# A change to a kernel

A Trainium2 kernel in raw Bass. Each change is traced through the code before it is run; then its result is given, and at the end why.

## The inputs

From the reference program:

~~~python
kernel_name = 'mk_gps_d1_gnn_r8_5b1157'
~~~

The reference program's inputs, by name, type and shape:

~~~text
x: float32 [1250, 768]
src: int32 [40000]
dst: int32 [40000]
edge_type_3: int32 [40000]
L0_gnn_W1: float32 [3, 768, 768]
L0_gnn_q1: float32 [768, 4]
L0_gnn_k1: float32 [768, 4]
L0_gnn_b1: float32 [768]
L0_gnn_W2: float32 [3, 768, 768]
L0_gnn_q2: float32 [768, 1]
L0_gnn_k2: float32 [768, 1]
L0_gnn_b2: float32 [768]
L0_mix_W_qkv: float32 [768, 2304]
L0_mix_b_qkv: float32 [2304]
L0_mix_W_out: float32 [768, 768]
L0_mix_b_out: float32 [768]
L0_ffn_weight_t: int8 [768, 768]
L0_ffn_bias: float32 [768]
~~~

## The kernel

This version passes the check below. Parts that the changes do not touch are left out, as marked.

~~~python
from contextlib import ExitStack
import concourse.bass as bass
from concourse import mybir
F32 = mybir.dt.float32
F16 = mybir.dt.float16
BF16 = mybir.dt.bfloat16
I32 = mybir.dt.int32
I8 = mybir.dt.int8
U16 = mybir.dt.uint16
ALU = mybir.AluOpType
ACT = mybir.ActivationFunctionType
AX = mybir.AxisListType
# ... lines 13 to 15 left out
D = 768
E = 40000
R = 3
H = 4
HD = D // H
# ... lines 21 to 28 left out
DB = 3 * WD
NDB = ND // DB
# ... lines 31 to 33 left out
CW = 384
XH = HD + 1
# ... lines 36 to 39 left out
PARTS = ((4, NDB), (0, 4))
BLOCKS = [b for b0, b1 in PARTS for b in range(b0, b1)]
# ... lines 42 to 58 left out
PM = 3 * K6
# ... lines 60 to 76 left out
def build(nc, x, src, dst, et, W1, q1, k1, b1, W2, q2, k2, b2, Wqkv, bqkv, Wo, bo, wf, bf, W1t, W2t, out):
    ctx = ExitStack()
    with ctx:
# ... lines 80 to 130 left out
        wst = [place(f"wst{j}", [P, K6, CW], F32, 30720 + 9216 * j) for j in range(2)]
        w_hi = [place(f"w_hi{j}", [P, K6, CW], F16, 49152 + 4608 * j) for j in range(2)]
        w_lo = [place(f"w_lo{j}", [P, K6, CW], F16, 58368 + 4608 * j) for j in range(2)]
# ... lines 134 to 213 left out
        he = place("he", [P, NDB, HD + 1], F32, 53760)
        he_z = place("he_z", [P, NDB, 1], F32, 201792)
        he_m = place("he_m", [P, NDB, HD], F32, 61536)
        he_e = place("he_e", [P, NDB, HD], F32, 194112)
# ... lines 218 to 251 left out
        xr_d = scratch("xr_d", (H, R, NB, P, HD), F32)
# ... lines 253 to 282 left out
        w_in = [sem(f"w_in{j}") for j in range(2)]
        w_hi_done = sem("w_hi_done")
        w_lo_done = sem("w_lo_done")
# ... lines 286 to 359 left out
        hm_step = sem("hm_step")
        hx_step = sem("hx_step")
        hf_done = sem("hf_done")
# ... lines 363 to 395 left out
        def weights_free(eng, c):
            if c < C_Q:
                eng.wait_ge(g_done, NB * (c + 1))
            elif c < C_O:
                eng.wait_ge(q_done, 3 * NRG * (c - C_Q + 1))
            else:
                eng.wait_ge(g_done, NB * (c - 1))
# ... lines 403 to 427 left out
        C_Q, C_O, C_X = 4, 6, 8
        C_2 = C_X + 2 * R
        def loads_to(c):
            return sum(K6 if C_X <= c1 < C_2 or c1 >= C_2 + 2 else 1 for c1 in range(c % 2, c + 1, 2))
        def parts_to(c):
            return c + 1 + 2 * max(0, c - C_2 - 1)
        def weights_piece(sp, m, k):
            if k == 0:
                sp.wait_ge(w_hi_done, C_X + m - 1)
                sp.wait_ge(w_lo_done, C_X + m - 1)
            sp.dma_start(wst[m % 2][:, k, :], CH[C_X + m][:, k, :]).then_inc(w_in[m % 2], 16)
# ... lines 439 to 450 left out
        def load_head(sp, g):
            sp.dma_start(xrh[g % 2][:, :, :, 0:HD].rearrange("p r b n -> p (r b) n"),
                         xr_d[g].rearrange("r b p n -> p (r b) n")).then_inc(xrh_in[g % 2], 16)
        def load_piece(sp, r, a):
            sp.dma_start(xrh[0][:, r, a * NB // 2:(a + 1) * NB // 2, 0:HD],
# ... lines 456 to 458 left out
        def bank_of(h, b):
            return b // 2 + (5 if b < PARTS[1][1] and h % 2 else 0)
        def store_h(sp, h, parts=(0, 1)):
            for q in parts:
                b0, b1 = PARTS[q]
                sp.wait_ge(hf_done, 2 * h + q + 1)
                sp.dma_start(h_d[b0 * DB:b1 * DB, h * HD:(h + 1) * HD].rearrange("(b p) n -> p b n", p=DB), he_m[0:DB, b0:b1, :]).then_inc(h_st, 16)
# ... lines 466 to 490 left out
        def _(sp):
            for p in range(NB // 2 - 1):
                sp.dma_start(X[:, 2 * p:2 * p + 2, :], x[2 * p * P:(2 * p + 2) * P, :].rearrange("(b p) d -> p b d", p=P)).then_inc(x_in[p], 16)
                if p == 0:
                    sp.dma_start(kbias[:, :], bqkv[D:3 * D].rearrange("(p c) -> p c", c=2 * K6)).then_inc(ob_io, 16)
                    sp.dma_start(wst[0][:, :, :], CH[0]).then_inc(w_in[0], 16)
# ... lines 497 to 508 left out
            def chunk_load(c):
                if c >= 2:
                    sp.wait_ge(w_hi_done, c - 1)
                    sp.wait_ge(w_lo_done, c - 1)
                sp.dma_start(wst[c % 2][:, :, :], CH[c]).then_inc(w_in[c % 2], 16)
# ... lines 514 to 631 left out
            sp.dma_start(b1_bc[:, :], b1.unsqueeze(0).to_broadcast([P, D])).then_inc(b1_in, 16)
# ... lines 633 to 657 left out
            load_h(sp, 1, HD)
            sp.wait_ge(mm_done, H * R * NB + 2)
            for m in range(2):
                sp.dma_start(wst[m][:, :, :], CH2[m]).then_inc(w_in[m], 16)
# ... lines 662 to 669 left out
            def weights_piece2(m, k):
                sp.dma_start(wst[m % 2][:, ds(k, 1), :], CH2[m][:, ds(k, 1), :]).then_inc(w_in[m % 2], 16)
            for m in range(2 * R):
                if m + 2 < 2 * R:
                    sp.wait_ge(w_hi_done, parts_to(C_2 + m))
                    sp.wait_ge(w_lo_done, parts_to(C_2 + m))
# ... lines 676 to 736 left out
        def _(pool):
# ... lines 738 to 772 left out
            def rstd_part(j, n, mean_var, out, rows=P, factor=1.0):
                pool.wait_ge(mv_done, n + 1)
                if factor == 1.0:
                    pool.tensor_tensor(vare[0:rows, j, :], mean_var[0:rows, 1:2], cst[0:rows, 0:1], ALU.add).then_inc(vare_done, 1)
                else:
                    pool.tensor_scalar(vare[0:rows, j, :], mean_var[0:rows, 1:2], 1e-5, factor ** -2, ALU.add, ALU.mult).then_inc(vare_done, 1)
                pool.wait_ge(vare_done, n + 1)
                pool.tensor_tensor(out[0:rows, :], vare[0:rows, j, :], cst[0:rows, 1:2], ALU.pow).then_inc(rstd_done, 1)
            def bias_parts():
# ... lines 782 to 785 left out
                pool.tensor_tensor(kres[:, :], kbias[:, :], ksplit[:, 0, :], ALU.subtract).then_inc(ob_step, 1)
# ... lines 787 to 789 left out
                pool.tensor_tensor(kbias[:, :], kres[:, :], ksplit[:, 1, :], ALU.subtract).then_inc(ob_step, 1)
# ... lines 791 to 793 left out
            for n in range(NB):
# ... lines 795 to 798 left out
                pool.tensor_tensor(nmr[:, j, :], cst[:, 4:5], mv[:, j, 0:1], ALU.subtract).then_inc(nmr_done, 1)
# ... lines 800 to 803 left out
            def codes_of(w):
# ... lines 805 to 807 left out
                with pool.Fori(0, count) as jj:
# ... lines 809 to 811 left out
                    for u in range(2):
# ... lines 813 to 815 left out
                        pool.tensor_tensor(cw[0:ET, ds(o, 1), TT * u:TT * u + TT].rearrange("p o n -> p (o n)"), codeT[0:ET, ds(t, TT)],
                                           neg_w[0:ET, ds(2 * w + u, 1)].to_broadcast([ET, TT]), ALU.add)
# ... lines 818 to 830 left out
            pool.tensor_tensor(qk[:, :, 1, :].rearrange("p k (t h) -> p k t h", t=2), qkn[:, :, :, :], qk[:, :, 0, :].rearrange("p k (t h) -> p k t h", t=2), ALU.subtract).then_inc(qk_ready, 1)
            pool.tensor_tensor(qk2[:, :, 1, :], qkn2[:, :, :], qk2[:, :, 0, :], ALU.subtract).then_inc(qk_ready, 1)
            pool.wait_ge(bias_in, 64)
            pool.tensor_tensor(ocol[:, :], ocol[:, :], o2col[:, :], ALU.add).then_inc(ob_step, 1)
            pool.tensor_tensor(bq1[:, :], bq_col[:, :], ones[:, 0:K6], ALU.add)
            pool.tensor_tensor(nbq[:, :], cst[:, 4:4 + K6], bq_col[:, :], ALU.subtract).then_inc(bq_done, 1)
            pool.memset(one3[:, :], 1.0)
            pool.wait_ge(ob_step, 6)
            pool.tensor_copy(osplit[:, 0, :], ocol[:, :]).then_inc(ob_step, 1)
            pool.wait_ge(ob_step, 7)
            pool.tensor_tensor(o2col[:, :], ocol[:, :], osplit[:, 0, :], ALU.subtract).then_inc(ob_step, 1)
            pool.wait_ge(ob_step, 8)
            pool.tensor_copy(osplit[:, 1, :], o2col[:, :]).then_inc(ob_step, 1)
            pool.wait_ge(ob_step, 9)
            pool.tensor_tensor(ocol[:, :], o2col[:, :], osplit[:, 1, :], ALU.subtract).then_inc(ob_step, 1)
            pool.wait_ge(ob_step, 10)
            pool.tensor_copy(osplit[:, 2, :], ocol[:, :]).then_inc(ob_step, 1)
            pool.tensor_copy(bsplit[:, 0, :], bcol[:, :]).then_inc(bf_step, 1)
            pool.wait_ge(bf_step, 1)
            pool.tensor_tensor(bres[:, :], bcol[:, :], bsplit[:, 0, :], ALU.subtract).then_inc(bf_step, 1)
            pool.wait_ge(bf_step, 2)
            pool.tensor_copy(bsplit[:, 1, :], bres[:, :]).then_inc(bf_step, 1)
            pool.wait_ge(bf_step, 3)
            pool.tensor_tensor(bcol[:, :], bres[:, :], bsplit[:, 1, :], ALU.subtract).then_inc(bf_step, 1)
            pool.wait_ge(bf_step, 4)
            pool.tensor_copy(bsplit[:, 2, :], bcol[:, :]).then_inc(bf_step, 1)
            with pool.Fori(W_V + 8, NWP) as w:
                codes_of(w)
            pool.wait_ge(ct_ev, NWP + 1)
            pool.memset(sel[:, :, :, :, :], 0.0).then_inc(sel_done, 1)
            pool.wait_ge(sel_done, 1)
            for h in range(H):
                for u in range(WU):
                    last = pool.affine_select(out=sel[:, h, u, :, :], in_=sel[:, h, u, :, :], compare_op=ALU.not_equal, fill=1.0, base=-(R * H + h),
                                              pattern=[[-H, R], [0, WN]], channel_multiplier=1)
            last.then_inc(sel_done, 1)
            for j in range(4):
                pool.wait_ge(oa_out[j], 16 * (2 * NB // 4))
            for j in range(2):
                pool.wait_ge(mb_out[j], 16 * NW // 2)
            pool.wait_ge(mk_step, H * NW)
            pool.wait_ge(mt_tr, NW)
            pool.wait_ge(g_done, 11 * NB)
            for j in range(2):
                pool.memset(pf[j][:, ND:ND + 4], 0.0)
            pool.memset(xrh[0][:, :, :, HD:HD + 1].rearrange("p r b o -> p (r b) o"), 1.0).then_inc(one_done, 1)
            pool.wait_ge(g_done, 12 * NB)
            pool.memset(xrh[1][:, :, :, HD:HD + 1].rearrange("p r b o -> p (r b) o"), 1.0).then_inc(one_done, 1)
# ... lines 879 to 884 stand in the diff
                pool.memset(ph2[j][:, GW:GW + 4], 0.0)
                pool.memset(pl2[j][:, GW:GW + 4], 0.0).then_inc(one_done, 1)
            def p_low(g, r, ss):
                for j in range(2):
                    n = H * R * NB + (g * R + r) * NB + 2 * ss + j
                    pool.wait_ge(phi_done, n - U2 + 1)
                    pool.wait_ge(mm_done, n + 1)
                    pool.tensor_tensor(pl2[j][:, 0:GW], p2[j][:, :], ph2[j][:, 0:GW], ALU.subtract).then_inc(plo_done, 1)
            p_low(0, 0, 0)
            pool.wait_ge(g_done, 18 * NB)
            for r in range(1, R):
                pool.memset(x2[r][:, :, 2 * D:2 * D + 1], 1.0).then_inc(one_done, 1)
            for g in range(NG):
                for r in range(R):
                    if g < NG - 1 or r == 0:
                        with pool.Fori(1 if g == 0 and r == 0 else 0, NB // 2) as ss:
                            p_low(g, r, ss)
                    else:
                        for ss in range(NB // 2):
                            p_low(g, r, ss)
                            for b in stats_of(r, ss):
                                rstd_part(b % 2, NB + b, fmv[:, b, :], frstd[:, b, :], DB, 50.0)
            for b in range(NDB - 2, NDB):
                rstd_part(b % 2, NB + b, fmv[:, b, :], frstd[:, b, :], DB, 50.0)
        @block.scalar
        def _(act):
            def w_hi_part(c):
                act.wait_ge(w_in[c % 2], 16 * loads_to(c))
                if c >= 2:
                    weights_free(act, c - 2)
                act.activation(w_hi[c % 2][:, :, :], wst[c % 2][:, :, :], ACT.Copy).then_inc(w_hi_done, 1)
            def normalise(p):
                for n in (2 * p, 2 * p + 1):
                    act.wait_ge(nmr_done, 2 * n + 2)
                    act.activation(xn[n % 2][:, :], X[:, n, :], ACT.Identity, bias=nmr[:, n % 4, :], scale=rstd[:, n % 4, :]).then_inc(ln_done, 1)
            def high_parts(p):
                for j in range(2):
                    for hf in range(2):
                        i = 2 * p + j
                        act.wait_ge(tr_done, 2 * i + hf + 1)
                        act.activation(xt_hi[:, 3 * hf:3 * hf + 3, i * P:(i + 1) * P],
                                       ps[:, 2 * j + hf, 0:3 * P].rearrange("p (k n) -> p k n", k=3), ACT.Copy).then_inc(th_done, 1)
            act.sem_inc(ct_ev, 1)
            act.sem_inc(ct_out[0], 16)
            act.sem_inc(ct_out[1], 16)
# ... lines 930 to 933 left out
            def keys(n, bank, j):
                act.activation(ev_m[j][:, :], ps[:, bank, 0:CW], ACT.Relu, scale=-1.0).then_inc(kv_m, 1)
# ... lines 936 to 944 left out
            w_hi_part(0)
# ... lines 946 to 950 left out
            w_hi_part(1)
# ... lines 952 to 963 left out
            w_hi_part(2)
# ... lines 965 to 971 left out
            w_hi_part(3)
# ... lines 973 to 975 left out
            for c in range(2):
# ... lines 977 to 982 left out
                w_hi_part(c + 4)
# ... lines 984 to 993 left out
            def exponential(n):
# ... lines 995 to 998 left out
                act.activation(q_m[g][:, :], ps[:, g, 0:RG], ACT.Relu, bias=nbq[:, q:q + 1], scale=-1.0).then_inc(q_mm, 1)
# ... lines 1000 to 1002 left out
            for h in range(NHQ):
# ... lines 1004 to 1009 left out
                if h == NHQ // 2:
                    w_hi_part(C_O)
# ... lines 1012 to 1014 left out
            w_hi_part(C_O + 1)
# ... lines 1016 to 1028 left out
            for g, (b0, b1) in enumerate(ROWS):
                act.wait_ge(kr_done, g + 1)
                act.activation(kq[:, b0 * P:b1 * P], ps[0:2 * R * H, g, 0:(b1 - b0) * P], ACT.Copy).then_inc(kr_out, 1)
# ... lines 1032 to 1042 left out
            def xr_part(n):
                if n % NB == 0 and n == 2 * NB:
                    act.wait_ge(g_free, 6 * NB + 2)
                if n >= 2 * NB:
                    act.wait_ge(ev_out[n % 2], 16 * ((n - 2 * NB) // 2) + 16)
                    act.wait_ge(g_done, 4 * NB + n + 1)
                    act.activation(ev[n % 2][:, :], ps[:, 6 + n % 2, 0:CW], ACT.Copy).then_inc(g_free, 1)
                if n % NB == NB - 1 and n // NB + 2 < 2 * R + 2:
                    w_hi_part(C_O + n // NB + 2)
            def mask(w):
                if w >= 2:
                    act.wait_ge(mt_tr, w - 1)
                if w >= CT_EARLY:
                    k = w - CT_EARLY
                    act.wait_ge(ct_in[2 + k % 2], 16 * (k // 2 + 1))
                else:
                    act.wait_ge(ct_in[min(w, 1)], 16 * (min(w, 1) + 1))
                act.activation(mt[w % 2][:, :, :].rearrange("p a (u k) -> p u a k", u=WU),
                               CT[:, WU * w:WU * w + WU, :, :, :].rearrange("p u a r d -> p u a (r d)"),
                               ACT.Relu, bias=cst[:, 3:4], scale=BIG).then_inc(mt_done, 1)
            def mask_out(w):
                o = 1024 * mask_bank(w)
                act.wait_ge(mt_tr, w + 1)
                if w >= 2:
                    act.wait_ge(mk_step, H * (w - 1))
                    act.wait_ge(mb_out[w % 2], 16 * (w // 2))
                act.activation(mb[w % 2][0:WK, :], psb[0:WK, o:o + ND], ACT.Copy).then_inc(mb_done, 1)
            mask(0)
            node_values(2)
            mask_out(0)
            mask(1)
            node_values(3)
            for w in range(NW):
                if w >= 1:
                    mask_out(w)
                    if w + 1 < NW:
                        mask(w + 1)
                for n in products_of(w):
                    xr_part(n)
            for n in range(S1 // PM, NE):
                xr_part(n)
                j = n - (NE - 6)
                if j == 0:
                    act.wait_ge(qb_in[0], 16)
                    act.wait_ge(w_lo_done, C_2)
                if 0 <= j < 2:
                    act.activation(tb[j][:, :], qbc[0][:, 1, :], ACT.Exp, bias=kcol_leak[:, j, 0:1]).then_inc(y_exp, 1)
# ... lines 1090 to 1106 stand in the diff
                for q, (b0, b1) in enumerate(PARTS):
                    act.wait_ge(mm_done, (h + 1) * R * NB + (2 if h < H - 1 else q + 1))
                    bank = bank_of(h, b0)
                    act.activation(he[0:DB, b0:b1, :].rearrange("p (a b) n -> p a (b n)", b=2), ps[0:DB, bank:bank + (b1 - b0) // 2, 0:2 * (HD + 1)],
                                   ACT.Copy).then_inc(he_done, 1)
            def pair(i, ss, sums_of=None):
                a, n = i % R * H + i // R, i * NB + 2 * ss
                for j in range(2):
                    act.wait_ge(v_step, n + j + 1)
                    act.activation(tb[j][:, :], qbc[i % 2][:, 1, :], ACT.Exp, bias=sub(kcol_leak, 2 * ss + j)[:, a:a + 1]).then_inc(y_exp, 1)
                if sums_of is not None:
                    head_sums(sums_of)
                for j in range(2):
                    act.wait_ge(p_done, n + j + 1)
                    act.activation(vb[j][:, :], qbc[i % 2][:, 0, :], ACT.Exp, bias=sub(kcol, 2 * ss + j)[:, R * H + a:R * H + a + 1]).then_inc(x_done, 1)
            for h in range(H):
                for r in range(R):
                    i = h * R + r
                    act.wait_ge(qb_in[i % 2], 16 * (i // 2 + 1))
                    if h >= 1 and r == 0:
                        pair(i, 0)
                        pair(i, 1, h - 1)
                        with act.Fori(2, NB // 2) as ss:
                            pair(i, ss)
# ... lines 1131 to 1138 stand in the diff
            head_sums(H - 1)
            def ht_hi(hf, k0, k1):
                for k in range(k0, k1):
                    b, n = BLOCKS[k], hf * NDB + k
                    act.wait_ge(tr_done, 2 * NB + n + 1)
# ... lines 1144 to 1154 stand in the diff
            act.wait_ge(kc_free, 2)
            act.activation(kcol_leak[:, :, 0:R], kcol[:, :, R:2 * R], ACT.Copy, scale=0.2).then_inc(kl_done, 1)
            w_hi_part(C_2 + 1)
            def x2_hi(m, ii):
                for j in range(2):
                    n = (2 * R + m) * NB + 2 * ii + j
                    act.wait_ge(ev_out[j], 16 * ((2 * R + m) * NB // 2 + ii) + 16)
                    act.wait_ge(g_done, 6 * NB + n + 1)
                    act.activation(ev2[j][:, 1, :], ps[:, 6 + j, 0:CW], ACT.Copy).then_inc(xr_hi, 1)
            def exp_v(g, r, ss):
                n = U2 + (g * R + r) * NB + 2 * ss
                for j in range(2):
                    act.wait_ge(v_step, V2_0 + 2 * (n - U2 + j) + 2)
                    act.activation(v2[j][:, :], v2[j][:, :], ACT.Exp).then_inc(x_done, 1)
            def p_hi(g, r, ss):
                n = U2 + (g * R + r) * NB + 2 * ss
                for j in range(2):
                    act.wait_ge(p_done, n + j + 3)
                    act.wait_ge(mm_done, n + j + 1)
                    act.activation(ph2[j][:, 0:GW], p2[j][:, :], ACT.Copy).then_inc(phi_done, 1)
            for m in range(2 * R):
                c = C_2 + m + 1
                if 1 <= m < 2 * R - 1:
                    with act.Fori(0, 3) as ii:
                        x2_hi(m, ii)
                        act.wait_ge(w_in[c % 2], 16 * loads_to(c))
                        weights_free(act, c - 2)
                        act.activation(w_hi[c % 2][:, ds(2 * ii, 2), :], wst[c % 2][:, ds(2 * ii, 2), :], ACT.Copy).then_inc(w_hi_done, 1)
                    with act.Fori(3, NB // 2) as ii:
                        x2_hi(m, ii)
                else:
                    with act.Fori(0, NB // 2 - 1) as ii:
                        x2_hi(m, ii)
                    if m == 2 * R - 1:
                        exp_v(0, 0, 0)
                    x2_hi(m, NB // 2 - 1)
            p_hi(0, 0, 0)
            def exponentials2(g, r, ss):
                exp_v(g, r, ss)
                p_hi(g, r, ss)
            def transposed(b):
                act.wait_ge(f_tr, b + 1)
                if b >= 2:
                    act.wait_ge(f_mm, b - 1)
                act.activation(fqt[b % 2][:, :, 0:DB], ps16[:, b % 2 if b >= 2 else 6 + b, 0:K6 * DB].rearrange("p (k n) -> p k n", k=K6), ACT.Identity,
                               bias=cst[:, 4 + K6:5 + K6]).then_inc(f_cp, 1)
            def quantised(b):
                act.wait_ge(f_step, 2 * b + 2)
                act.activation(fq[b][0:DB, :], fn[b % 2][0:DB, :], ACT.Relu, bias=cst[0:DB, 2:3]).then_inc(fq_done, 1)
            for g in range(NG):
# ... lines 1205 to 1226 left out
        def _(dve):
# ... lines 1228 to 1232 left out
            def tables(k):
                if k == 0:
# ... lines 1235 to 1238 left out
                    dve.scalar_tensor_tensor(e_key[:, 0:2, :], e_flt[:, 0:2, 1, :], 3.0, e_flt[:, 0:2, 2, :], ALU.mult, ALU.add)
                    dve.scalar_tensor_tensor(e_key[0:rest, 2, :], e_flt[0:rest, 2, 1, :], 3.0, e_flt[0:rest, 2, 2, :], ALU.mult, ALU.add).then_inc(e_step, 1)
# ... lines 1241 to 1251 left out
                elif k == 1:
                    for rows, c in edges:
                        last = dve.tensor_scalar(e_blk[0:rows, c, :], e_flt[0:rows, c, 0, :], 1.0 / P, -(P - 1) / (2.0 * P), ALU.mult, ALU.add)
                    last.then_inc(blk_done, 1)
                    dve.wait_ge(blk_done, 1)
                    for rows, c in edges:
                        last = dve.tensor_scalar(e_blk[0:rows, c, :], e_blk[0:rows, c, :], MAGIC, None, ALU.add)
                    last.then_inc(blk_done, 1)
                    dve.wait_ge(blk_done, 2)
                    for rows, c in edges:
                        last = dve.tensor_scalar(e_blk[0:rows, c, :], e_blk[0:rows, c, :], MAGIC, float(A_STEP), ALU.subtract, ALU.mult)
                    last.then_inc(blk_done, 1)
                    dve.wait_ge(blk_done, 3)
                    for rows, c in edges:
                        dve.tensor_tensor(e_code[0:rows, c, :], e_blk[0:rows, c, :], e_key[0:rows, c, :], ALU.add)
                        last = dve.scalar_tensor_tensor(e_lo[0:rows, c, :], e_blk[0:rows, c, :], -float(P) / A_STEP, e_flt[0:rows, c, 0, :], ALU.mult, ALU.add)
# ... lines 1268 to 1270 left out
                elif k == 2:
# ... lines 1272 to 1276 left out
                elif k == 3:
# ... lines 1278 to 1283 left out
                    dve.scalar_tensor_tensor(srow[:, 0, :], ovl[:, :], -1000.0, tix[:, 1, :], ALU.mult, ALU.add)
# ... lines 1285 to 1288 left out
                elif k == 4:
# ... lines 1290 to 1292 left out
                    dve.tensor_tensor(tab[:, 5:6], tab[:, 4:5], tab[:, 0:1], ALU.subtract).then_inc(e_base, 1)
                    dve.wait_ge(e_base, 2)
                    dve.tensor_scalar(tab[:, 6:7], tab[:, 5:6], 1.0, float(TT // 2), ALU.max, ALU.add).then_inc(e_base, 1)
                    dve.wait_ge(e_base, 3)
                    dve.tensor_scalar(tab[:, 7:8], tab[:, 6:7], 1.0 / TT, MAGIC, ALU.mult, ALU.add).then_inc(e_base, 1)
                    dve.wait_ge(e_base, 4)
                    dve.tensor_scalar(tab[:, 1:2], tab[:, 7:8], MAGIC, 0.5, ALU.subtract, ALU.subtract).then_inc(e_row, 1)
                elif k == 5:
# ... lines 1301 to 1311 left out
            def lo_half(i, j, hf):
                dve.wait_ge(th_done, 2 * i + hf + 1)
                dve.tensor_tensor(xt_lo[:, 3 * hf:3 * hf + 3, ds(i * P, P)],
                                  ps[:, 2 * j + hf, 0:3 * P].rearrange("p (k n) -> p k n", k=3),
                                  xt_hi[:, 3 * hf:3 * hf + 3, ds(i * P, P)], ALU.subtract).then_inc(tl_done, 1)
# ... lines 1317 to 1341 left out
            def w_lo_part(c):
                dve.wait_ge(w_hi_done, c + 1)
                dve.wait_ge(w_lo_done, c)
                if c >= 2:
                    weights_free(dve, c - 2)
                dve.tensor_tensor(w_lo[c % 2][:, :, :], wst[c % 2][:, :, :], w_hi[c % 2][:, :, :], ALU.subtract).then_inc(w_lo_done, 1)
            def count_part(w):
                one_hots(*window(dve, w))
            def k_part(c, n, bank, j, k_block):
                dve.wait_ge(kv_e, n + 1)
                dve.scalar_tensor_tensor(k_block[:, c * CW:(c + 1) * CW], ps[:, bank, 0:CW], 0.0, ev_m[j][:, :], ALU.max, ALU.add).then_inc(kv_out, 1)
# ... lines 1353 to 1357 left out
            w_lo_part(0)
# ... lines 1359 to 1376 left out
            w_lo_part(1)
# ... lines 1378 to 1385 left out
            for i0, i1 in ((0, 1), (1, NB // 2)):
# ... lines 1387 to 1391 left out
                if i0 == 0:
                    w_lo_part(2)
            for c in range(2):
                for i0, i1 in ((0, 1), (1, NB // 2)):
# ... lines 1396 to 1399 left out
                    if i0 == 0:
                        w_lo_part(3 + c)
# ... lines 1402 to 1413 left out
            def wt_low(t, k):
                dve.wait_ge(wt_hi_done, t + 1)
                dve.scalar_tensor_tensor(wt_lo[k][:, :], wt[k][:, :], SPLIT, wt_hi[k][:, :], ALU.mult, ALU.subtract).then_inc(wt_lo_done, 1)
            def query_out(n):
                g, q = n % NRG, n // NRG
                dve.wait_ge(q_ee, n + 1)
                dve.scalar_tensor_tensor(QF[:, q, g * RG:(g + 1) * RG], ps[:, g, 0:RG], bq1[:, q:q + 1], q_m[g][:, :],
                                         ALU.add, ALU.max).then_inc(q_out, 1)
            dve.wait_ge(bq_done, 1)
            for h in range(NHQ):
# ... lines 1424 to 1432 left out
                if h == 1:
                    w_lo_part(5)
# ... lines 1435 to 1454 left out
            for i in range(NB):
                if i + 1 < NB:
                    normalised(i + 1)
                for hf in range(2):
                    dve.wait_ge(y_hi, 2 * i + hf + 1)
                    dve.tensor_tensor(yt_lo[:, 3 * hf:3 * hf + 3, i * P:(i + 1) * P], ps[:, 2 + hf, 0:3 * P].rearrange("p (k n) -> p k n", k=3),
                                      yt_hi[:, 3 * hf:3 * hf + 3, i * P:(i + 1) * P], ALU.subtract).then_inc(y_lo, 1)
                if i == 0:
                    dve.wait_ge(wqk_step, 2)
                    dve.scalar_tensor_tensor(wqk_f[:, :, :], ps[:, 4, 0:K6 * 4 * R * H].rearrange("p (k s n) -> p k s n", k=K6, s=2)[:, :, 0, :], SPLIT ** -2,
                                             wqk_s[:, :, :], ALU.mult, ALU.add).then_inc(wqk_step, 1)
                    dve.scalar_tensor_tensor(wqk2_f[:, :, :], ps[:, 5, 0:K6 * 4 * R].rearrange("p (k s n) -> p k s n", k=K6, s=2)[:, :, 0, :], SPLIT ** -2,
                                             wqk2_s[:, :, :], ALU.mult, ALU.add).then_inc(wqk_step, 1)
                if i == 1:
                    dve.wait_ge(wqk_step, 6)
                    dve.tensor_tensor(wqk_lo[:, :, :], wqk_f[:, :, :], wqk_hi[:, :, :], ALU.subtract).then_inc(wqk_step, 1)
                    dve.tensor_tensor(wqk2_lo[:, :, :], wqk2_f[:, :, :], wqk2_hi[:, :, :], ALU.subtract).then_inc(wqk_step, 1)
                if i == NB - 2:
                    w_lo_part(C_O)
            dve.wait_ge(kc_done, 1)
            dve.tensor_copy(kcol[:, :, :], ps[:, 4, 0:NB * 2 * R * H].rearrange("p (i n) -> p i n", i=NB)).then_inc(kc_free, 1)
            def o_out(n):
                dve.wait_ge(oa_in[n % 4], 16 * (n // 4 + 1))
                dve.wait_ge(g_done, 4 * NB + n + 1)
                dve.tensor_tensor(oa[n % 4][:, :], ps[:, 6 + n % 2, 0:CW], oa[n % 4][:, :], ALU.add).then_inc(g_free, 1)
            o_out(0)
            w_lo_part(C_O + 1)
            for n in range(1, PRE - 1):
                o_out(n)
            for w in range(NW):
# ... lines 1485 to 1487 left out
                for k, h in enumerate(range(H - 1, -1, -1)):
# ... lines 1489 to 1496 left out
                    dve.tensor_tensor_reduce(out=tt_junk[k][0:WK, :], in0=kbc[0:WK, h, :], in1=mb[w % 2][0:WK, :], scale=1.0, scalar=2 * BIG,
                                             op0=ALU.subtract, op1=ALU.max, accum_out=mkt[0:WK, h, w:w + 1]).then_inc(mk_step, 1)
                if w in LO_AT:
                    w_lo_part(C_X + LO_AT.index(w))
            def softmax_tables(t0, nh, tr_count, q_sem, q_count, mr, qr, al, al2, mx, mx2, tq):
                dve.wait_ge(t_tr, tr_count)
                dve.tensor_copy(mr[0:NW, :, :], ps[0:NW, 0, 0:nh * WK].rearrange("p (h k) -> p h k", h=nh)).then_inc(t_step, 1)
                dve.wait_ge(q_sem, q_count)
                dve.wait_ge(t_step, t0 + 1)
                qv = qr[0:NW, :, :].rearrange("p (r h) d -> p r h d", r=R)
                for r in range(R):
                    dve.tensor_tensor(al[0:NW, r, :, :].rearrange("p h (u d) -> p h u d", u=WU),
                                      mr[0:NW, :, :].rearrange("p h (u r d) -> p h u r d", u=WU, r=R)[:, :, :, r, :],
                                      qv[:, r, :, :].rearrange("p h (u d) -> p h u d", u=WU), ALU.add).then_inc(t_step, 1)
                dve.wait_ge(t_step, t0 + 4)
                flat = al[0:NW, :, :, :].rearrange("p a b c -> p (a b c)")
                dve.scalar_tensor_tensor(al2[0:NW, :, :, :].rearrange("p a b c -> p (a b c)"), flat, 0.2, flat, ALU.mult, ALU.max).then_inc(t_step, 1)
                dve.wait_ge(t_step, t0 + 5)
                dve.tensor_tensor(mx[0:NW, :, :], al2[0:NW, 0, :, :], al2[0:NW, 1, :, :], ALU.max).then_inc(t_step, 1)
                dve.wait_ge(t_step, t0 + 6)
                dve.tensor_tensor(mx2[0:NW, :, :], mx[0:NW, :, :], al2[0:NW, 2, :, :], ALU.max).then_inc(t_step, 1)
                dve.wait_ge(t_step, t0 + 7)
                dve.scalar_tensor_tensor(mx[0:NW, :, :], mx2[0:NW, :, :], 1e-2 * BIG, mx2[0:NW, :, :], ALU.is_gt, ALU.mult).then_inc(t_step, 1)
                dve.wait_ge(t_step, t0 + 8)
                tv = tq[0:NW, :, :, :].rearrange("p s (r h) d -> p s r h d", r=R)
                for r in range(R):
                    dve.tensor_tensor(tv[:, 0, r, :, :], qv[:, r, :, :], mx[0:NW, :, :], ALU.subtract).then_inc(t_step, 1)
                    dve.scalar_tensor_tensor(tv[:, 1, r, :, :], qv[:, r, :, :], 0.2, mx[0:NW, :, :], ALU.mult, ALU.subtract).then_inc(t_step, 1)
            softmax_tables(0, H, 1, qr_in, 16, mr, qr, al, al2, mx, mx2, tq)
            dve.sem_inc(v_step, 2)
            dve.sem_inc(p_done, 2)
            dve.sem_inc(plo_done, 2)
            dve.sem_inc(mm_done, 2)
            def head_z(h, q):
                b0, b1 = PARTS[q]
                dve.wait_ge(he_done, 2 * h + q + 1)
                dve.tensor_scalar(he_z[0:DB, b0:b1, :], he[0:DB, b0:b1, HD:HD + 1], 1e-30, None, ALU.max).then_inc(hz_step, 1)
                dve.wait_ge(hz_step, 4 * h + 2 * q + 1)
                dve.reciprocal(he_z[0:DB, b0:b1, :], he_z[0:DB, b0:b1, :]).then_inc(hz_step, 1)
            def head_scaled(h, blocks):
                q = 0 if blocks[0] >= PARTS[0][0] else 1
                dve.wait_ge(hz_step, 4 * h + 2 * q + 2)
                if h >= 1:
                    dve.wait_ge(h_st, 32 * h)
                elif blocks[0] == BLOCKS[0]:
                    dve.wait_ge(b1_in, 16)
                for b in blocks:
                    last = dve.scalar_tensor_tensor(he_m[0:DB, b, :], he[0:DB, b, 0:HD], he_z[0:DB, b, :], b1_bc[0:DB, h * HD:(h + 1) * HD],
                                                    ALU.mult, ALU.add)
# ... lines 1546 to 1554 stand in the diff
                if k == 0:
                    head_z(h, 0)
                    head_z(h, 1)
                elif k < 6:
                    head_scaled(h, BLOCKS[2 * k - 2:2 * k])
                elif k in (8, 9):
                    head_out(h, 0, *((4, 7), (7, NDB))[k - 8])
                elif k in (11, 12):
                    head_out(h, 1, *((0, 2), (2, 4))[k - 11])
            def weights_pair(i, ss, vb=vb):
                n = i * NB + 2 * ss
                for j in range(2):
                    dve.wait_ge(y_exp, n + j + 1)
                    dve.wait_ge(x_done, n + j + 1)
                    dve.wait_ge(p_done, n + j + 1)
                    dve.scalar_tensor_tensor(vb[j][:, :], vb[j][:, :], 2.0, tb[j][:, :], ALU.min, ALU.max).then_inc(v_step, 1)
                for j in range(2):
                    dve.wait_ge(v_step, n + j + 3)
                    dve.wait_ge(mm_done, n + j + 1)
                    dve.scalar_tensor_tensor(pf[j][:, 0:ND].rearrange("p (w d) -> p w d", d=WN), vb[j][:, :].rearrange("p (w d) -> p w d", d=WN), 2.0,
                                             CT[:, :, ds(2 * ss + j, 1), r, :].rearrange("p w o d -> p w (o d)"),
                                             ALU.min, ALU.mult).then_inc(p_done, 1)
            for h in range(H):
                for r in range(R):
                    i = h * R + r
                    if h == 0:
                        if r == 0:
                            dve.wait_ge(g_done, 11 * NB)
                            weights_pair(0, 0, vb_f)
                        with dve.Fori(1 if r == 0 else 0, NB // 2) as ss:
                            weights_pair(i, ss)
                    else:
                        for ss in range(NB // 2):
                            weights_pair(i, ss)
                            if 5 * r + ss >= 2:
                                head_piece(h - 1, 5 * r + ss - 2)
            for q in range(2):
                head_z(H - 1, q)
                for k in range(3 - q):
                    head_scaled(H - 1, BLOCKS[6 * q + 2 * k:6 * q + 2 * k + 2])
            def ht_lo(hf, k0, k1):
                for k in range(k0, k1):
                    b, n = BLOCKS[k], hf * NDB + k
                    dve.wait_ge(th_done, 2 * NB + n + 1)
                    dve.tensor_tensor(xt_lo[:, 3 * hf:3 * hf + 3, b * DB:(b + 1) * DB],
                                      ps[:, n % 4, 0:3 * DB].rearrange("p (k n) -> p k n", k=3),
                                      xt_hi[:, 3 * hf:3 * hf + 3, b * DB:(b + 1) * DB], ALU.subtract).then_inc(tl_done, 1)
            ht_lo(0, 0, 4)
            for q in range(2):
# ... lines 1604 to 1610 stand in the diff
            def x2_lo(m, ii):
                for j in range(2):
                    dve.wait_ge(xr_hi, m * NB + 2 * ii + j + 1)
                    dve.tensor_tensor(ev2[j][:, 0, :], ps[:, 6 + j, 0:CW], ev2[j][:, 1, :], ALU.subtract).then_inc(g_free, 1)
            def maxima2(m, ii):
                for jw in range(2):
                    w = 2 * (NB // 2 * (m - M2_0) + ii) + jw
                    dve.wait_ge(mb_in[jw], 16 * (NB // 2 * (m - M2_0) + ii) + 16)
                    dve.wait_ge(mk2_step, 2 * w + 4)
                    dve.memset(tick[:, jw:jw + 1], 0.0)
                    dve.tensor_tensor_reduce(out=tt_junk2[jw][0:WK, :], in0=kbc2[0:WK, :], in1=mb2[jw][0:WK, :], scale=1.0, scalar=2 * BIG,
                                             op0=ALU.subtract, op1=ALU.max, accum_out=mk2[jw][0:WK, :]).then_inc(mk2_step, 1)
                    dve.wait_ge(mk2_step, 2 * w + 5)
                    dve.tensor_copy(mkt[0:WK, 0, ds(w, 1)], mk2[jw][0:WK, :]).then_inc(mk2_step, 1)
            def low_piece(c, k):
                dve.wait_ge(w_hi_done, parts_to(c - 1) + k + 1)
                weights_free(dve, c - 2)
                dve.tensor_tensor(w_lo[c % 2][:, ds(2 * k, 2), :], wst[c % 2][:, ds(2 * k, 2), :], w_hi[c % 2][:, ds(2 * k, 2), :],
                                  ALU.subtract).then_inc(w_lo_done, 1)
            def p_v(g, r, ss):
                n = U2 + (g * R + r) * NB + 2 * ss
                for j in range(2):
                    s = 2 * ss + j
                    dve.wait_ge(p_done, n + j + 1)
                    dve.tensor_scalar(v2[j][:, :], qb2[g % 2][:, 1, r, :], sub(kcol_leak, s)[:, r:r + 1], None, ALU.add).then_inc(v_step, 1)
                    dve.wait_ge(v_step, V2_0 + 2 * (n - U2 + j) + 1)
                    dve.scalar_tensor_tensor(v2[j][:, :], qb2[g % 2][:, 0, r, :], sub(kcol, s)[:, R + r:R + r + 1], v2[j][:, :],
                                             ALU.add, ALU.max).then_inc(v_step, 1)
            def p_count(g, r, ss):
                n = U2 + (g * R + r) * NB + 2 * ss
                for j in range(2):
                    dve.wait_ge(x_done, n + j + 1)
                    dve.wait_ge(plo_done, n - U2 + j + 1)
                    dve.scalar_tensor_tensor(p2[j][:, :].rearrange("p (w d) -> p w d", d=WN), v2[j][:, :].rearrange("p (w d) -> p w d", d=WN), 2.0,
                                             CT[:, g * GN:(g + 1) * GN, ds(2 * ss + j, 1), r, :].rearrange("p w o d -> p w (o d)"),
                                             ALU.min, ALU.mult).then_inc(p_done, 1)
            for m in range(2 * R):
                c = C_2 + m + 1
                if m == M2_0:
                    dve.wait_ge(k2_in, 16 * WU * R)
                for i0, i1 in ((0, 1), (1, 4), (4, NB // 2)):
                    if m == 2 * R - 1 and i0 == 4:
                        dve.wait_ge(q2b_in[0], 16)
                        p_v(0, 0, 0)
                    with dve.Fori(i0, i1) as ii:
# ... lines 1656 to 1660 left out
                    if i0 == 0 and m == 0:
                        w_lo_part(c)
# ... lines 1663 to 1665 left out
            def group_out(g, blocks=(0, 1)):
                dve.wait_ge(mm_done, H * R * NB + (g + 1) * R * NB + 2)
                for b in blocks:
# ... lines 1669 to 1678 left out
                    for hf in range(2):
                        dve.scalar_tensor_tensor(y[0:DB, hf * CW:(hf + 1) * CW], ps[0:DB, bank + hf, 0:CW], oz[b][0:DB, 1:2],
                                                 ac[b][0:DB, hf * CW:(hf + 1) * CW], ALU.mult, ALU.add).then_inc(o_step, 1)
# ... lines 1682 to 1684 left out
            def quantise(b):
# ... lines 1686 to 1689 left out
                dve.tensor_scalar(fn[j][0:DB, :], fx[0:DB, b, :], fmv[0:DB, b, 0:1], frstd[0:DB, b, :], ALU.subtract, ALU.mult).then_inc(f_step, 1)
                dve.wait_ge(f_step, 2 * b + 1)
                dve.tensor_scalar(fn[j][0:DB, :], fn[j][0:DB, :], MAGIC, MAGIC + 127.0, ALU.add, ALU.min).then_inc(f_step, 1)
            for g in range(NG):
                dve.wait_ge(q2b_in[g % 2], 16 * (g // 2 + 1))
                for r in range(R):
# ... lines 1696 to 1711 left out
                    elif 1 <= g < NG - 1 and r < 2:
# ... lines 1713 to 1718 left out
            def block_out(b):
                dve.wait_ge(f_mm, b + 1)
                for hf in range(2):
                    cols = slice(hf * CW, (hf + 1) * CW)
                    dve.scalar_tensor_tensor(fx[0:DB, b, cols], ps[0:DB, 4 + 2 * (b % 2) + hf, 0:CW], 0.02 * 0.01, fx[0:DB, b, cols],
                                             ALU.mult, ALU.add).then_inc(f_out, 1)
# ... lines 1725 to 1729 left out
        def _(pe):
# ... lines 1731 to 1756 left out
            def product(c, t_hi, t_lo, i, bank, bias=False):
                hi, lo = w_hi[c % 2], w_lo[c % 2]
# ... lines 1759 to 1786 left out
            pe.wait_ge(w_lo_done, 1)
# ... lines 1788 to 1808 left out
            for c in range(1, 4):
                pe.wait_ge(w_lo_done, c + 1)
# ... lines 1811 to 1852 left out
            def query_part(n):
                g, q = n % NRG, n // NRG
                cc, fb = C_Q + q // 3, q % 3
                if n % (3 * NRG) == 0:
                    pe.wait_ge(w_lo_done, cc + 1)
                if n >= NRG:
                    pe.wait_ge(q_out, n - NRG + 1)
                for k in range(K6):
                    w_h, w_l = w_hi[cc % 2][:, k, fb * P:(fb + 1) * P], w_lo[cc % 2][:, k, fb * P:(fb + 1) * P]
# ... lines 1862 to 1916 left out
            def node_rows(n, layer):
                pe.wait_ge(kc_free, layer)
                for g, (b0, b1) in enumerate(ROWS):
                    for i in range(b0, b1):
                        last = pe.transpose(ps[0:n, g, (i - b0) * P:(i - b0 + 1) * P], kcol[:, i, 0:n], ident[:, :])
# ... lines 1922 to 1937 left out
            def product_steps(q0, q1):
                for q in range(q0, q1):
                    n, k, step = q // PM, q % PM // 3, q % 3
                    c, i = C_O + n // NB, n % NB
                    if q % PM == 0:
                        if i == 0:
                            pe.wait_ge(w_lo_done, c + 1)
                        pe.wait_ge(g_free, 4 * NB + n + 1)
                    w = w_lo[c % 2] if step == 1 else w_hi[c % 2]
                    t_hi, t_lo = (yt_hi, yt_lo) if c < C_X else (xt_hi, xt_lo)
                    a = t_lo if step == 2 else t_hi
# ... lines 1949 to 1985 left out
            def unit_products(n, h, r, s, j, first):
                x = xrh[h % 2][:, r, :, :][:, ds(s, 1), :].rearrange("p o n -> p (o n)")
                out = [ps[:, bank_of(h, b), b % 2 * (HD + 1):(b % 2 + 1) * (HD + 1)] for b in range(NDB)]
                pe.wait_ge(p_done, n + 3)
                for b in range(NDB):
                    if first and h >= 1 and b == PARTS[0][0]:
# ... lines 1992 to 2006 left out
            for b0, b1 in PARTS:
                for j in range(2):
                    pe.wait_ge(p_done, H * R * NB + j + 1)
                    for b in range(b0, b1):
                        o = b % 2 * (HD + 1)
                        mm = pe.matmul(ps[:, bank_of(H - 1, b), o:o + HD + 1], pf[j][:, b * DB:b * DB + P], xrh[(H - 1) % 2][:, R - 1, NB - 2 + j, :],
# ... lines 2013 to 2015 left out
            for hf in range(2):
                pe.wait_ge(hn_in[hf], 16)
                for i, b in enumerate(BLOCKS):
                    if hf == 1 and b in (PARTS[0][0], PARTS[1][0]):
                        pe.wait_ge(hf_done, 2 * H - (1 if b else 0))
# ... lines 2021 to 2031 left out
            for m in range(2 * R):
                cc = C_2 + m
                pe.wait_ge(w_lo_done, parts_to(cc))
# ... lines 2035 to 2138 left out
~~~

## The check

Each version is built for the chip and then run in the instruction-level simulator with its race detector on. The run must end, and the outputs must be finite and agree with the reference within bounds. A version can fail by a data race, a semaphore race, a deadlock, NaN or inf, wrong values, a read of memory that it has not written, or a refusal by the build. The simulator fills memory that was never written with NaN and refuses most reads of bytes that still belong to an earlier tile. The race detector takes semaphore waits and drains, with what follows from them, as order. Queue order serves between TensorE's matmuls and transposes, except in the row-tile case below; on another engine it does not order a compute instruction's write after an earlier compute instruction's read, whatever the distance. It also counts as data races, when nothing orders them, two engines on one PSUM bank and 32-partition quadrant, reads included; two matmuls from different row tiles of one tiling mode into one bank and quadrant; and two Pool instructions in which different Q7 cores both read or both write the same 16 partitions, the cores being counted from each operand's start partition. A wait on an engine's compute instruction covers its earlier compute instructions. Most reads of SBUF or PSUM bytes last written under another tensor's name are refused, padding included.

## Change 1, to the kernel above

~~~diff
--- before.py
+++ after.py
@@ -879,6 +879,12 @@
             pool.wait_ge(mm_done, H * R * NB + 2)
             pool.memset(xt_hi[:, :, ND:NPAD], 0.0)
             pool.memset(xt_lo[:, :, ND:NPAD], 0.0).then_inc(pad_done, 1)
+            pool.wait_ge(w_in[C_2 % 2], 16 * loads_to(C_2))
+            weights_free(pool, C_2 - 2)
+            pool.tensor_copy(w_hi[C_2 % 2][:, :, :], wst[C_2 % 2][:, :, :]).then_inc(w_hi_done, 1)
+            pool.wait_ge(hf_done, 2 * H)
+            pool.wait_ge(w_hi_done, C_2 + 1)
+            pool.tensor_tensor(w_lo[C_2 % 2][:, :, :], wst[C_2 % 2][:, :, :], w_hi[C_2 % 2][:, :, :], ALU.subtract).then_inc(w_lo_done, 1)
             pool.wait_ge(tq_st, 32)
             pool.memset(x2[0][:, :, 2 * D:2 * D + 1], 1.0)
             for j in range(2):
@@ -1090,17 +1096,15 @@
                 elif 2 <= j < 4:
                     act.activation(vb_f[j - 2][:, :], qbc[0][:, 0, :], ACT.Exp, bias=kcol[:, j - 2, R * H:R * H + 1]).then_inc(x_done, 1)
             def head_tail(h, step):
-                b0, b1 = PARTS[step // 3]
-                if step % 3 == 0:
-                    act.wait_ge(hm_step, 2 * h + step // 3 + 1)
+                b0, b1 = PARTS[step // 2]
+                if step % 2 == 0:
+                    act.wait_ge(hm_step, 2 * h + step // 2 + 1)
                     if h >= 1:
                         act.wait_ge(hf_done, 2 * h)
                     act.activation(he_e[0:DB, b0:b1, :], he_m[0:DB, b0:b1, :], ACT.Relu, scale=-1.0).then_inc(hx_step, 1)
-                elif step % 3 == 1:
-                    act.wait_ge(hx_step, 6 * h + step)
+                else:
+                    act.wait_ge(hx_step, 4 * h + step)
                     act.activation(he_e[0:DB, b0:b1, :], he_e[0:DB, b0:b1, :], ACT.Exp, scale=-1.0).then_inc(hx_step, 1)
-                else:
-                    act.activation(he[0:DB, b0:b1, 0:HD], he_m[0:DB, b0:b1, :], ACT.Relu).then_inc(hx_step, 1)
             def head_sums(h):
                 if h >= 1:
                     act.wait_ge(hf_done, 2 * h)
@@ -1131,8 +1135,8 @@
                     elif h >= 1:
                         for ss in range(NB // 2):
                             pair(i, ss)
-                            if 2 <= 5 * (r - 1) + ss < 8:
-                                head_tail(h - 1, 5 * (r - 1) + ss - 2)
+                            if 3 <= 5 * (r - 1) + ss < 7:
+                                head_tail(h - 1, 5 * (r - 1) + ss - 3)
                     else:
                         with act.Fori(1 if i == 0 else 0, NB // 2) as ss:
                             pair(i, ss)
@@ -1144,11 +1148,10 @@
                     act.activation(xt_hi[:, 3 * hf:3 * hf + 3, b * DB:(b + 1) * DB],
                                    ps[:, n % 4, 0:3 * DB].rearrange("p (k n) -> p k n", k=3), ACT.Copy).then_inc(th_done, 1)
             ht_hi(0, 0, 4)
-            for step in range(6):
+            for step in range(4):
                 head_tail(H - 1, step)
             ht_hi(0, 4, NDB)
             ht_hi(1, 0, NDB)
-            w_hi_part(C_2)
             for g, (b0, b1) in enumerate(ROWS):
                 act.wait_ge(kr_done, len(ROWS) + g + 1)
                 act.activation(kq2[:, b0 * P:b1 * P], ps[0:2 * R, g, 0:(b1 - b0) * P], ACT.Copy).then_inc(kr_out, 1)
@@ -1546,9 +1549,9 @@
                 if blocks[-1] == PARTS[q][1] - 1:
                     last.then_inc(hm_step, 1)
             def head_out(h, q, b0, b1):
-                dve.wait_ge(hx_step, 6 * h + 3 * q + 3)
+                dve.wait_ge(hx_step, 4 * h + 2 * q + 2)
                 to = he_m[0:DB, b0:b1, :] if h < H - 1 else hn[1][0:DB, b0:b1, HD:CW]
-                last = dve.scalar_tensor_tensor(to, he_e[0:DB, b0:b1, :], -1.0, he[0:DB, b0:b1, 0:HD], ALU.add, ALU.add)
+                last = dve.scalar_tensor_tensor(to, he_e[0:DB, b0:b1, :], -1.0, he_m[0:DB, b0:b1, :], ALU.add, ALU.max)
                 if b1 == PARTS[q][1]:
                     last.then_inc(hf_done, 1)
             def head_piece(h, k):
@@ -1604,7 +1607,6 @@
                 head_out(H - 1, q, *PARTS[q])
             ht_lo(0, 4, NDB)
             ht_lo(1, 0, NDB)
-            w_lo_part(C_2)
             dve.wait_ge(kc_done, 2)
             dve.tensor_copy(kcol[:, :, 0:2 * R], ps[:, 4, 0:NB * 2 * R].rearrange("p (i n) -> p i n", i=NB)).then_inc(kc_free, 1)
             dve.sem_inc(mk2_step, 4)
~~~

### Trace

**Step 1, the hunks in order.**
- Pool, after the `pad_done` memsets: it now waits on `w_in[0]` and `g_done`, copies `wst[0]` to `w_hi[0]` (+1 `w_hi_done`), waits `hf_done` 2H and `w_hi_done` C_2+1, then subtracts into `w_lo[0]` (+1 `w_lo_done`).
- `head_tail`: four steps instead of six. The Relu into `he` is gone, and `hx_step` rises by 4 per head.
- Its call sites: slots 3..6 with `- 3`.
- Scalar tail: `range(4)`, and `w_hi_part(C_2)` is removed.
- `head_out`: waits 4h+2q+2, in1 becomes `he_m`, and op1 becomes max.
- Vector tail: `w_lo_part(C_2)` is removed.

**Step 2, the ELU arithmetic.** `he_e` = exp(-relu(-x)). For x > 0 it is 1, so max(0, x) = x. For x < 0 it is exp(x), and exp(x)-1 ≥ x, so max gives exp(x)-1. Same function as before. For h < 3, output and in1 are the same `he_m` elements under the same pattern, and each is read before it is replaced. All operands are SBUF fp32 at partition 0, so the starting quadrants agree.

**Step 3, the `hx_step` counts.** For h=0: step 0 makes 1, step 1 waits 1 and makes 2, step 2 makes 3, step 3 waits 3 and makes 4. `head_out(0,0)` waits 2 and `head_out(0,1)` waits 4. For h=3: steps end at 16, and the waits are 14 and 16. Does any overwrite lose its guard? `head_sums(h)` overwrites `he` after `hf_done` 2h, which covers `head_scaled`'s reads on Vector. `he_e` is rewritten after `hf_done` 2h as well. `he_m` is rewritten by `head_scaled` after `h_st` 32h, and Scalar's reads of it precede `hx_step`, already waited by `head_out`. These close.

**Step 4, interleaving.** With NB/2 = 5, Scalar runs step 0 after pair 8 of a head, step 1 after 9, step 2 after 10, step 3 after 11. Vector finishes part 0 (`hm_step`) after pair 5 and part 1 after pair 7. It calls `head_out` q=0 after pair 10 and q=1 after pair 13. Scalar's step 1 follows its pair 9, and Vector's pair 10 needs Scalar's pair 10, already past that step. No cycle here.

**Step 5, Pool's operands and counts.** C_2 = 8 + 6 = 14. `loads_to(14)` covers c1 = 0,2,4,6 at one each, 8,10,12 at six each, and 14 at one: 23, so the wait is 368. `weights_free(pool, 12)` waits `g_done` 11·NB. All operands lie in SBUF, and a Pool copy or subtract there is legal. The subtract waits on the copy's `w_hi_done` count, and each core touches its own partitions in both.

**Step 6, overlapping space.** `w_lo[0]` is 58368..62976. `he` with NDB = 10 is 7720 bytes, 53760..61480, and `he_m` is 61536..69216. `w_lo[0]` therefore overlaps both. Pool waits `hf_done` 8, which `head_out(3,1)` raises after Vector's last `he_m` reads. Scalar's `he_m` reads came before `hx_step` 16, waited there too. `w_hi[0]` is 49152..53760 and stops exactly where `he` starts. Other tenants of those bytes are in lines left out. Nothing printed shows a conflict.

**Step 7, can Pool's waits stall for ever?** `hf_done` 8 needs Scalar's four tail steps and Vector's `head_out`, neither of which needs chunk 14's parts. The `pad_done` increment precedes the added block. Vector's later `w_lo_part(15)` waits `w_hi_done` 16 and `w_lo_done` 15, both reachable.

**Step 8, who now increments `w_hi_done`.** Chunks 0..13 come from Scalar, giving 14. Pool waited `mm_done` 122 and `g_done` 12·NB, so those fourteen precede it. The fifteenth is Pool's copy. The sixteenth is Scalar's `w_hi_part(C_2 + 1)`. Is Scalar's increment ordered after Pool's? `w_hi_part(15)` waits only `w_in[1]` and `weights_free(act, 13)`, and never `w_hi_done`. The load of `wst[1]` is issued by SP in `for m in range(2)` after `mm_done` 122, with no wait on chunk 14's conversion. Before it Scalar passes `th` work, `kr_done`, and `kc_free` 2. `kc_free` 2 comes from Vector after `kc_done` 2, and Vector no longer holds `w_lo_part(C_2)`, which earlier waited `w_hi_done` 15. TensorE's printed wait for chunk 14, `pe.wait_ge(w_lo_done, parts_to(cc))`, stands in the layer-2 product loop after the transposes. Some intermediate TensorE lines are left out, but no printed link reaches back to Pool's copy. `pad_done` precedes that copy, so it cannot cover it.

**Step 9, consequence.** Pool waits `w_hi_done >= 15` before its subtract. With the count at 14, Scalar's increment for chunk 15 can raise it to 15 while Pool's copy is unfinished. Queue issue does not mean completion, and `hf_done` 8 says nothing of the copy. SP's `wait_ge(w_hi_done, parts_to(C_2))`, also 15, has the same ambiguity, though its `w_lo_done` wait follows. By comparison, `xr_part` makes Scalar wait `g_free` 6·NB+2 when that semaphore changes hands from Vector, and `w_lo_part(15)` waits `w_lo_done` 15, which orders Vector's increment after Pool's. `w_hi_part` has no counterpart.

**Step 10, the low-part semaphore.** `w_lo_done` 15 is Pool's and 16 is Vector's after `dve.wait_ge(w_lo_done, 15)`. That handover is ordered.

**Step 11, weighing.** The ELU rewrite and its counts hold, and the overlap with `he_m` is guarded. The remaining fault is the handover of `w_hi_done`: two engines increment it with no order between them, and a wait for 15 can be met by either. In a typical schedule the Pool copy finishes far earlier, so the values would likely be right; the detector judges order, not timing. The forecast is a semaphore race.

Verdict before the run: it fails with a semaphore race (chance of passing: 13 in 100).

### Result

The version failed with a semaphore race.

~~~text
SemaphoreRace: Activation (I-4075) increments semaphore 118:w_hi_done from 15 to 16 and is not ordered after Pool (I-1917)'s wait for it >= 15, which can be met by Pool (I-1914) (incremented it to 15) and also by this update: on hardware the wait may pass after either.
~~~

## Trying a fix

Step 8 found it: I-4075 is Scalar's `w_hi_part(C_2 + 1)`, raising 118:w_hi_done to 16. I-1914 is Pool's copy (15), and I-1917's wait is `C_2 + 1` = 15. Scalar must wait for 15 first. The printed `w_lo_done` handover already has such a wait.

~~~diff
--- before.py
+++ after.py
@@ -1158,4 +1158,5 @@
             act.wait_ge(kc_free, 2)
             act.activation(kcol_leak[:, :, 0:R], kcol[:, :, R:2 * R], ACT.Copy, scale=0.2).then_inc(kl_done, 1)
+            act.wait_ge(w_hi_done, C_2 + 1)
             w_hi_part(C_2 + 1)
             def x2_hi(m, ii):
~~~

Scalar has made only 14 increments, so its wait for 15 needs Pool's copy, the last increment that Pool's wait counts; the sixteenth follows it. SP's wait for 15 gains the same order. Pool's copy precedes its `hf_done` wait and needs nothing from Scalar's chunk 15, so no cycle shows. Counts and space stay unchanged. The remaining risk is a later fault, likely in left-out tenants or waits, that this stop hid. Chance of passing: 86 in 100.

The patched version passed the check.

The run confirms that waiting for Pool's copy orders the `w_hi_done` handover; the patched version was not run on a chip. It cures the fault with no more order than needed: Scalar's increment follows the copy but need not follow Pool's wait. It gives up the overlap of Scalar's chunk-15 conversion with that copy and keeps the whole change. No other printed place needs mending, and no hunk was tested alone.

## Why change 1 failed

The check's rule decides: an increment that a `>=` wait does not count, but that could meet it in place of one it counts, must be ordered after that wait or after the increments it counts. Before the change, Scalar made both increments in its own order. Harm on a chip is unclear: the premature pass is possible, but copy and subtract use the same partitions, so each Q7 core reads its own output. The Trainium skill's GPSIMD page warns about data written by a different core.

The trace in hindsight. Step 8 decided it, by asking whether Scalar's sixteenth increment follows Pool's fifteenth and finding no wait that orders them; step 9 carried that to Pool's wait. Recounted and holding: 368, 11·NB, `mm_done` 122, `parts_to(14)` = 15 and the `hx_step` values 14 and 16. Step 6 left other tenants of the bytes to lines left out, and step 8 noted unseen TensorE lines; the result shows that no hidden link ordered the pair. The patched version keeps the ELU rewrite and the Pool placement and passes, so the simulator found no fault in them together. The ambiguity that step 9 saw in SP's wait for 15 is removed by the same added line.

To carry over. When part of a counted semaphore's increments moves to another engine, check at both ends of the handover that the later increment is ordered after the increments that a wait for the earlier value counts, or after that wait itself, so that the later increment cannot meet the wait in place of the earlier one. Here the `w_lo_done` side had such a wait and the `w_hi_done` side had none.
